# A change to a kernel

A Trainium2 kernel in raw Bass. Each change is traced through the code before it is run; then its result is given, and at the end why.

## The inputs

The reference program's inputs, by name, type and shape:

~~~text
L0_attn_x: float32 [32, 256, 128]
L0_attn_Wq: float32 [128, 128]
L0_attn_bq: float32 [128]
L0_attn_Wk: float32 [128, 128]
L0_attn_bk: float32 [128]
L0_attn_Wv: float32 [128, 128]
L0_attn_bv: float32 [128]
L0_attn_Wo: float32 [128, 128]
L0_attn_bo: float32 [128]
L0_attn_Er: float32 [256, 8]
L0_ffn_weights: float32 [128, 128]
L0_ffn_scale: float32 [128]
L0_ffn_bias: float32 [128]
L1_attn_w_qkv: float32 [128, 3072]
L1_attn_w_out: float32 [1024, 128]
L1_attn_b_out: float32 [128]
L1_attn_w_th: float32 [16, 16]
L1_ffn_gate_w: float32 [8, 128]
L1_ffn_expert_w: float32 [8, 128, 128]
L2_attn_W_qkv: float32 [384, 128]
L2_ffn_Wr: float32 [128, 16]
L2_ffn_Wg: float32 [16, 128, 64]
L2_ffn_Wu: float32 [16, 128, 64]
L2_ffn_Wd: float32 [16, 64, 128]
L2_ffn_Sg: float32 [128, 128]
L2_ffn_Su: float32 [128, 128]
L2_ffn_Sd: float32 [128, 128]
L3_attn_w_qkv: float32 [128, 384]
L3_attn_b_qkv: float32 [384]
L3_attn_w_out: float32 [128, 128]
L3_attn_b_out: float32 [128]
L3_ffn_w_gate: int32 [384, 128]
L3_ffn_w_up: int32 [384, 128]
L3_ffn_w_down: int32 [128, 384]
~~~

## The kernel

This version passes the check below. Parts that the changes do not touch are left out, as marked.

~~~python
from contextlib import ExitStack
import numpy as np
import concourse.bass as bass
from concourse import mybir
F32 = mybir.dt.float32
BF16 = mybir.dt.bfloat16
I32 = mybir.dt.int32
ALU = mybir.AluOpType
ACT = mybir.ActivationFunctionType
AX = mybir.AxisListType
P = 128
S = 256
# ... lines 13 to 62 left out
    at, cols, parts = {}, 0, []
# ... lines 64 to 67 left out
        at[name] = (cols, a.shape[1])
# ... lines 69 to 72 left out
class Signal:
    def __init__(self, nc, name, per=1):
        self.sem, self.per = nc.alloc_semaphore(name=name), per
    def at(self, t, k):
        return t * self.per + k
# ... lines 78 to 87 left out
def network(nc, ins, out):
# ... lines 89 to 92 left out
    with ctx:
# ... lines 94 to 130 left out
        with nc.cleanup_on_exit():
            stored = Signal(nc, "stored")
# ... lines 133 to 140 left out
def setup(nc, ins, g):
    wt, const, bias_row, ones_row, col, c = (g[k] for k in ("wt", "const", "bias_row", "ones_row", "col", "c"))
    bank, wqx, er_win, mix, wd2, x_all = (g[k] for k in ("bank", "wqx", "er_win", "mix", "wd2", "x_all"))
    with ExitStack() as ctx:
# ... lines 145 to 156 left out
        loaded, x_in, prepared, turned, moved, chain = (Signal(nc, n) for n in (
            "loaded", "x_in", "prepared", "turned", "moved", "chain"))
        small_ps, er_ready, shifted = (Signal(nc, n) for n in ("small_ps", "er_ready", "shifted"))
# ... lines 160 to 258 left out
                        h = par * 8 + hp
                        did(dve.tensor_copy(wqx[:, hp, 64 * par:64 * par + 64].rearrange("p (i d) -> p i d", d=DK),
                                            wt[:, WQ0:WQ0 + 1, DK * h:DK * h + DK].broadcast_to([P, 8, DK])))
                settle()
                dve.memset(half_ident[0:1, 0:1], 0.5).then_inc(moved.sem, 1)
                dve.wait_ge(small_ps.sem, 2)
                dve.tensor_copy(er_rev[:, :], bank[6][:, :]).then_inc(er_ready.sem, 1)
            @block.tensor
            def _(pe):
                pe.wait_ge(prepared.sem, 1)
                for b in range(7):
                    lo, hi = 4 * b, min(4 * b + 4, NWT)
                    for k in range(lo, hi):
                        rows = 8 if k == GW1 else P
                        last = pe.transpose(bank[b][:, (k - lo) * P:(k - lo) * P + rows], raw[0:rows, k, :],
                                            c("ident")[0:rows, 0:rows])
                    last.then_inc(turned.sem, 1)
                pe.matmul(bank[7][:, 0:HEADS], c("spread_heads")[0:HEADS, :], thT[:, :], start=True, stop=True).then_inc(small_ps.sem, 1)
                pe.wait_ge(moved.sem, 1)
                for t in range(2):
                    last = pe.matmul(bank[6][:, :], er_rep[:, t, :, :].rearrange("p h d -> p (h d)"), back[:, t, :],
                                     start=(t == 0), stop=(t == 1))
                last.then_inc(small_ps.sem, 1)
def x_tiles(g, t, n):
    return g["x_all"][:, bass.ds(t * (n * P), n * P)].rearrange("p (k d) -> p k d", d=P)
def norm_parts(nc, sb, pre, n):
    return {
        "n": n, "stats": sb(pre + "stats", [P, n, 6]), "mv": sb(pre + "mv", [P, n, 2]), "apart": sb(pre + "apart", [P, n]), "mean": sb(pre + "mean", [P, n]), "var": sb(pre + "var", [P, n]),
        "power": sb(pre + "power", [P, n]), "rstd": sb(pre + "rstd", [P, n]), "xn": sb(pre + "xn", [P, n, P]),
        "var_ready": Signal(nc, pre + "var_ready"), "rstd_ready": Signal(nc, pre + "rstd_ready"),
        "xn_ready": Signal(nc, pre + "xn_ready", n), "steps": Signal(nc, pre + "norm_steps", n + 5), "power_set": Signal(nc, pre + "power_set"),
    }
def norm_stats(dve, g, ln, t):
    n, x = ln["n"], x_tiles(g, t, ln["n"])
    ch = Chain(dve, ln["steps"], t)
    for k in range(n):
        ch.did(dve.bn_stats(ln["stats"][:, k, :], x[:, k, :]))
    ch.settle()
    ch.did(dve.tensor_tensor(ln["mv"][:, :, 0:2], ln["stats"][:, :, 1:3], ln["stats"][:, :, 4:6], ALU.add))
    ch.did(dve.tensor_tensor(ln["apart"][:, :], ln["stats"][:, :, 1], ln["stats"][:, :, 4], ALU.subtract))
    ch.settle()
    ch.did(dve.tensor_scalar(ln["mean"][:, :], ln["mv"][:, :, 0], 0.5, None, ALU.mult))
    ch.did(dve.tensor_tensor(ln["apart"][:, :], ln["apart"][:, :], ln["apart"][:, :], ALU.mult))
    ch.settle()
    ch.did(dve.scalar_tensor_tensor(out=ln["var"][:, :], in0=ln["apart"][:, :], scalar=P / 4, in1=ln["mv"][:, :, 1], op0=ALU.mult, op1=ALU.add))
    ch.settle()
    ch.end()
    dve.tensor_scalar(ln["var"][:, :], ln["var"][:, :], 1.0 / P, EPS, ALU.mult, ALU.add).then_inc(ln["var_ready"].sem, 1)
def norm_apply(dve, g, ln, t):
    n, x = ln["n"], x_tiles(g, t, ln["n"])
    dve.wait_ge(ln["rstd_ready"].sem, ln["rstd_ready"].at(t, 1))
    for k in range(n):
        dve.tensor_scalar(ln["xn"][:, k, :], x[:, k, :], ln["mean"][:, k:k + 1], ln["rstd"][:, k:k + 1],
                          ALU.subtract, ALU.mult).then_inc(ln["xn_ready"].sem, 1)
def norm_vector(dve, g, ln, t):
    norm_stats(dve, g, ln, t)
    norm_apply(dve, g, ln, t)
def norm_pool(pool, ln, t):
    pool.wait_ge(ln["var_ready"].sem, ln["var_ready"].at(t, 1))
    pool.tensor_tensor(ln["rstd"][:, :], ln["var"][:, :], ln["power"][:, :], ALU.pow).then_inc(ln["rstd_ready"].sem, 1)
def norm_pool_setup(pool, ln):
    pool.memset(ln["power"][:, :], -0.5).then_inc(ln["power_set"].sem, 1)
    pool.wait_ge(ln["power_set"].sem, 1)
def turn_tokens(pe, g, ln, ps, signal, t):
    for k in range(ln["n"]):
        pe.wait_ge(ln["xn_ready"].sem, ln["xn_ready"].at(t, k + 1))
        last = pe.transpose(ps[:, k * P:(k + 1) * P], ln["xn"][:, k, :], g["c"]("ident"))
    last.then_inc(signal.sem, 1)
def add_bias(pe, g, out, row, stop):
    return pe.matmul(out, g["ones_row"][:, :], g["bias_row"][:, row * P:(row + 1) * P], start=False, stop=stop)
def each_turn(eng, n, turn):
    if n > 1:
        with eng.Fori(0, n - 1) as t:
            turn(t, t + 1)
    turn(n - 1, None)
def ffn0(nc, g, NB, pre):
    N = 4
    with ExitStack() as ctx:
        sb = lambda name, shape, dt=F32: ctx.enter_context(nc.sbuf_tensor(name, shape, dt))
        ln = norm_parts(nc, sb, pre, N)
# ... lines 339 to 344 stand in the diff
            @block.vector
            def _(dve):
                def turn(t, nxt):
# ... lines 348 to 362 stand in the diff
            def _(pool):
                norm_pool_setup(pool, ln)
                with pool.Fori(0, turns) as t:
                    norm_pool(pool, ln, t)
            @block.scalar
            def _(act):
                with act.Fori(0, turns) as t:
                    act.wait_ge(xT_ps.sem, xT_ps.at(t, 1))
                    act.copy(xT[:, :], turned[:, :]).then_inc(xT_ready.sem, 1)
            @block.tensor
# ... lines 373 to 378 stand in the diff
                    last.then_inc(y_ps.sem, 1)
                    if nxt is not None:
                        turn_tokens(pe, g, ln, turned, xT_ps, nxt)
                turn_tokens(pe, g, ln, turned, xT_ps, 0)
                each_turn(pe, turns, turn)
def ffn1(nc, g, NB, pre):
    N, E = 4, 8
    SPREAD, OWN = 6, 4
    with ExitStack() as ctx:
        sb = lambda name, shape, dt=F32: ctx.enter_context(nc.sbuf_tensor(name, shape, dt))
        ln = norm_parts(nc, sb, pre, N)
        xT_new = sb(pre + "xT_new", [P, N * P])
        xT = sb(pre + "xT", [P, N * P])
        score = sb(pre + "score", [P, N, E])
        key = sb(pre + "key", [P, N, E])
        chosen = sb(pre + "chosen", [P, N, 2 * E])
        best = sb(pre + "best", [P, N])
        choice = sb(pre + "choice", [2 * E, N * P], BF16)
        rows = sb(pre + "rows", [2 * E, E * P], BF16)
        own = sb(pre + "own", [P, OWN, N * P])
        names = ("xT_ps", "xT_ready", "adopted", "gate_ps", "routed", "choice_ps", "choice_ready", "rows_ready", "cleared", "added")
        s = {n: Signal(nc, pre + n) for n in names}
        spread_ps, own_ready, own_used = (Signal(nc, pre + n, E) for n in ("spread_ps", "own_ready", "own_used"))
        routing = Signal(nc, pre + "routing", 6)
        misc, acc, spread_b = g["bank"][0], g["bank"][1], g["bank"][2:2 + SPREAD]
        turns = NB * 2 // N
        c = g["c"]
        with nc.Block() as block:
            @block.vector
            def _(dve):
                def route(t):
                    ch = Chain(dve, routing, t)
                    dve.wait_ge(s["gate_ps"].sem, s["gate_ps"].at(t, 1))
                    ch.did(dve.tensor_copy(score[:, :, :], misc[:, 0:N * E].rearrange("p (k e) -> p k e", e=E)))
                    ch.settle()
                    first_largest(dve, ch, score, best, key, chosen[:, :, 0:E], c("rank8"), N, E)
                    ch.end()
                    dve.nop().then_inc(s["routed"].sem, 1)
                def choice_in(t):
                    dve.wait_ge(s["choice_ps"].sem, s["choice_ps"].at(t, 1))
                    dve.tensor_copy(choice[:, :], misc[0:2 * E, :]).then_inc(s["choice_ready"].sem, 1)
                def turn(t, nxt):
                    dve.wait_ge(s["adopted"].sem, s["adopted"].at(t, 1))
                    for e in range(E):
                        dve.wait_ge(spread_ps.sem, spread_ps.at(t, e + 1))
                        if e >= OWN:
                            dve.wait_ge(own_used.sem, own_used.at(t, e - OWN + 1))
                        dve.tensor_tensor(own[:, e % OWN, :], spread_b[e % SPREAD][:, :], xT[:, :], ALU.mult).then_inc(own_ready.sem, 1)
                        if nxt is not None:
                            if e == 0:
                                norm_stats(dve, g, ln, nxt)
                            if e == 1:
                                norm_apply(dve, g, ln, nxt)
                            if e == 5:
                                route(nxt)
                    if nxt is not None:
                        choice_in(nxt)
                    dve.wait_ge(own_used.sem, own_used.at(t, E))
                    x = x_tiles(g, t, N)
                    dve.tensor_tensor(x, acc[:, :].rearrange("p (k d) -> p k d", d=P), x, ALU.add).then_inc(s["added"].sem, 1)
                dve.nop().then_inc(s["added"].sem, 1)
                dve.memset(chosen[:, :, :], 0.0).then_inc(s["cleared"].sem, 1)
                dve.tensor_copy(rows[:, :].rearrange("p (e d) -> p e d", d=P),
                                c("ident")[0:2 * E, 0:E].unsqueeze(2).broadcast_to([2 * E, E, P])).then_inc(s["rows_ready"].sem, 1)
                norm_vector(dve, g, ln, 0)
                dve.wait_ge(s["cleared"].sem, 1)
                route(0)
                choice_in(0)
                each_turn(dve, turns, turn)
            @block.gpsimd
            def _(pool):
                norm_pool_setup(pool, ln)
                with pool.Fori(0, turns) as t:
                    norm_pool(pool, ln, t)
            @block.scalar
            def _(act):
                def x_in(t):
                    act.wait_ge(s["xT_ps"].sem, s["xT_ps"].at(t, 1))
                    act.copy(xT_new[:, :], misc[:, :]).then_inc(s["xT_ready"].sem, 1)
                def adopt(t):
# ... lines 459 to 469 left out
            def _(pe):
# ... lines 471 to 484 left out
                def turn(t, nxt):
# ... lines 486 to 488 left out
                    for e in range(E):
# ... lines 490 to 498 left out
                        if nxt is not None:
                            if e == 2:
                                turn_tokens(pe, g, ln, misc, s["xT_ps"], nxt)
# ... lines 502 to 506 left out
                turn_tokens(pe, g, ln, misc, s["xT_ps"], 0)
# ... lines 508 to 523 left out
def ffn2(nc, g, NB, pre):
# ... lines 525 to 527 left out
    with ExitStack() as ctx:
        sb = lambda name, shape, dt=F32: ctx.enter_context(nc.sbuf_tensor(name, shape, dt))
        ln = norm_parts(nc, sb, pre, N)
# ... lines 531 to 549 left out
        names = ("xT_ps", "xT_ready", "adopted", "logit_ps", "shifted", "exped", "weight_ready", "split", "wT_ps", "wT_ready", "pick_ready", "cleared")
        s = {n: Signal(nc, pre + n) for n in names}
        pair_ps, tanhed, gated, hid_used = (Signal(nc, pre + n, NP) for n in ("pair_ps", "tanhed", "gated", "hid_used"))
        share_ready, hid_ready = Signal(nc, pre + "share_ready", NP - 1), Signal(nc, pre + "hid_ready", NP - 1)
        chain = Signal(nc, pre + "chain", NP)
        routing = Signal(nc, pre + "routing", 1 + 3 + 5 + 1 + 5 + 1)
        splitting = Signal(nc, pre + "splitting", 5)
        added = Signal(nc, pre + "added")
# ... lines 558 to 562 left out
        with nc.Block() as block:
            @block.vector
            def _(dve):
# ... lines 566 to 606 left out
                def turn(t, nxt):
# ... lines 608 to 610 left out
                    for j in range(NP):
# ... lines 612 to 618 left out
                        if nxt is not None:
                            if j == 0:
                                norm_stats(dve, g, ln, nxt)
                            if j == 1:
                                norm_apply(dve, g, ln, nxt)
# ... lines 624 to 639 left out
                dve.nop().then_inc(added.sem, 1)
# ... lines 641 to 666 left out
            def _(act):
                def x_in(t):
                    act.wait_ge(s["xT_ps"].sem, s["xT_ps"].at(t, 1))
# ... lines 670 to 698 left out
            def _(pe):
# ... lines 700 to 720 left out
                def turn(t, nxt):
                    pe.wait_ge(s["adopted"].sem, s["adopted"].at(t, 1))
                    pe.wait_ge(s["wT_ready"].sem, s["wT_ready"].at(t, 1))
                    for j in range(NP):
# ... lines 725 to 737 left out
                        if nxt is not None:
                            if j == 2:
                                turn_tokens(pe, g, ln, misc, s["xT_ps"], nxt)
# ... lines 741 to 747 left out
                turn_tokens(pe, g, ln, misc, s["xT_ps"], 0)
# ... lines 749 to 751 left out
def ffn3(nc, g, NB, pre):
    N, NH = 4, 3
    with ExitStack() as ctx:
        sb = lambda name, shape, dt=F32: ctx.enter_context(nc.sbuf_tensor(name, shape, dt))
        ln = norm_parts(nc, sb, pre, N)
# ... lines 757 to 759 left out
        xT_ps, xT_ready = Signal(nc, pre + "xT_ps"), Signal(nc, pre + "xT_ready")
        part_ps, tanhed, hid_ready, down_ps = (Signal(nc, pre + n, NH) for n in ("part_ps", "tanhed", "hid_ready", "down_ps"))
        chain = Signal(nc, pre + "chain", NH)
        added = Signal(nc, pre + "added")
# ... lines 764 to 766 left out
        with nc.Block() as block:
            @block.vector
            def _(dve):
                def turn(t, nxt):
                    ch = Chain(dve, chain, t)
                    for j in range(NH):
# ... lines 773 to 778 left out
                        if nxt is not None and j == 0:
                            norm_apply(dve, g, ln, nxt)
# ... lines 781 to 784 left out
                dve.nop().then_inc(added.sem, 1)
# ... lines 786 to 793 left out
            def _(act):
                def x_in(t):
                    act.wait_ge(xT_ps.sem, xT_ps.at(t, 1))
# ... lines 797 to 806 left out
            def _(pe):
                def turn(t, nxt):
# ... lines 809 to 812 left out
                    if nxt is not None:
                        turn_tokens(pe, g, ln, misc, xT_ps, nxt)
# ... lines 815 to 821 left out
                turn_tokens(pe, g, ln, misc, xT_ps, 0)
                each_turn(pe, turns, turn)
def att2(nc, g, NB, pre):
    N = 2
    with ExitStack() as ctx:
        sb = lambda name, shape, dt=F32: ctx.enter_context(nc.sbuf_tensor(name, shape, dt))
        ln = norm_parts(nc, sb, pre, N)
# ... lines 829 to 836 left out
        names = ("xT_ps", "xT_ready", "qk_ps", "qk_ready", "v_ps", "v_ready", "score_ps", "low_ready", "exped", "probT_ps", "probT_ready", "out_ps")
        s = {n: Signal(nc, pre + n, 2 if n == "exped" else 1) for n in names}
        chain = Signal(nc, pre + "chain", 3)
        turned, qk_b, v_b, score_b, probT_b, out_b = g["bank"][0:6]
        with nc.Block() as block:
            @block.vector
            def _(dve):
# ... lines 844 to 846 left out
                def turn(t, nxt):
# ... lines 848 to 850 left out
                    if nxt is not None:
                        norm_stats(dve, g, ln, nxt)
                        norm_apply(dve, g, ln, nxt)
# ... lines 854 to 873 left out
            def _(act):
                def x_in(t):
                    act.wait_ge(s["xT_ps"].sem, s["xT_ps"].at(t, 1))
# ... lines 877 to 894 left out
            def _(pe):
# ... lines 896 to 908 left out
                def turn(t, nxt):
# ... lines 910 to 914 left out
                    if nxt is not None:
                        turn_tokens(pe, g, ln, turned, s["xT_ps"], nxt)
# ... lines 917 to 925 left out
                turn_tokens(pe, g, ln, turned, s["xT_ps"], 0)
# ... lines 927 to 929 left out
def att0(nc, g, NB, pre):
    N, U, R = 2, S // 8, S // 16
    with ExitStack() as ctx:
        sb = lambda name, shape, dt=F32: ctx.enter_context(nc.sbuf_tensor(name, shape, dt))
        ln = norm_parts(nc, sb, pre, N)
# ... lines 935 to 946 left out
        s = {n: Signal(nc, pre + n) for n in ("xT_ps", "xT_ready", "proj_ps", "q_ready", "k_ready", "v_ready",
                                              "o_ps", "oT_ready", "out_ps", "cleared", "added")}
        qx_ps, qx_read, heads_ready = Signal(nc, pre + "qx_ps", 4), Signal(nc, pre + "qx_read", 4), Signal(nc, pre + "heads_ready", 4)
        score_ps, low_ready, inverted, normed, probT_ps, moved_act, moved_dve = (Signal(nc, pre + n, R) for n in (
            "score_ps", "low_ready", "inverted", "normed", "probT_ps", "moved_act", "moved_dve"))
        exped = Signal(nc, pre + "exped", 2 * R)
# ... lines 953 to 961 left out
        with nc.Block() as block:
            @block.vector
            def _(dve):
# ... lines 965 to 982 left out
                def turn(t, nxt):
                    for r in range(R + 2):
# ... lines 985 to 1002 left out
                        if nxt is not None:
                            if r == 1:
                                norm_stats(dve, g, ln, nxt)
                            if r == 2:
                                norm_apply(dve, g, ln, nxt)
# ... lines 1008 to 1042 left out
            def _(act):
                def x_in(t):
                    act.wait_ge(s["xT_ps"].sem, s["xT_ps"].at(t, 1))
# ... lines 1046 to 1077 left out
            def _(pe):
# ... lines 1079 to 1115 left out
                def turn(t, nxt):
                    scores(t, 1)
                    for r in range(R):
# ... lines 1119 to 1125 left out
                        if nxt is not None:
                            if r == 4:
                                turn_tokens(pe, g, ln, turned, s["xT_ps"], nxt)
# ... lines 1129 to 1147 left out
                turn_tokens(pe, g, ln, turned, s["xT_ps"], 0)
# ... lines 1149 to 1153 left out
def att3(nc, g, NB, pre):
    N = 2
    with ExitStack() as ctx:
        sb = lambda name, shape, dt=F32: ctx.enter_context(nc.sbuf_tensor(name, shape, dt))
        ln = norm_parts(nc, sb, pre, N)
# ... lines 1159 to 1173 left out
        s = {n: Signal(nc, pre + n) for n in ("xT_ps", "xT_ready", "qk_ps", "lin_ready", "exped", "part_ready", "swapped", "feat_ready", "swap_ps", "rot_ready",
                                              "v_ps", "v_ready", "oT_ready", "out_ps", "cleared")}
        pick_ready, q_ready = Signal(nc, pre + "pick_ready", 8), Signal(nc, pre + "q_ready", 2)
        den_ps, num_ps, logged, inverted, w_ready, w_used = (Signal(nc, pre + n, HEADS) for n in (
            "den_ps", "num_ps", "logged", "inverted", "w_ready", "w_used"))
        refined = Signal(nc, pre + "refined", 2 * HEADS)
        added = Signal(nc, pre + "added")
# ... lines 1181 to 1185 left out
        with nc.Block() as block:
            @block.vector
            def _(dve):
# ... lines 1189 to 1197 left out
                def turn(t, nxt):
                    for h in range(HEADS):
# ... lines 1200 to 1210 left out
                        if nxt is not None:
                            if h == 0:
                                norm_stats(dve, g, ln, nxt)
                            if h == 2:
                                norm_apply(dve, g, ln, nxt)
# ... lines 1216 to 1262 left out
            def _(act):
                def x_in(t):
                    act.wait_ge(s["xT_ps"].sem, s["xT_ps"].at(t, 1))
# ... lines 1266 to 1309 left out
            def _(pe):
# ... lines 1311 to 1342 left out
                def turn(t, nxt):
                    pe.wait_ge(s["v_ready"].sem, s["v_ready"].at(t, 1))
                    for h in range(HEADS):
# ... lines 1346 to 1350 left out
                        if nxt is not None:
                            if h == 3:
                                turn_tokens(pe, g, ln, turned, s["xT_ps"], nxt)
# ... lines 1354 to 1365 left out
                turn_tokens(pe, g, ln, turned, s["xT_ps"], 0)
# ... lines 1367 to 1370 left out
def att1(nc, g, NB, pre):
# ... lines 1372 to 1374 left out
    with ExitStack() as ctx:
        sb = lambda name, shape, dt=F32: ctx.enter_context(nc.sbuf_tensor(name, shape, dt))
        ln = norm_parts(nc, sb, pre, N)
# ... lines 1378 to 1389 left out
        s = {n: Signal(nc, pre + n) for n in ("xT_ps", "xT_ready", "first_ps", "first_ready", "out_ps", "cleared", "out_read")}
        q_ps, q_act, q_dve = (Signal(nc, pre + n, G // 2) for n in ("q_ps", "q_act", "q_dve"))
        k_ps, k_ready = Signal(nc, pre + "k_ps", G), Signal(nc, pre + "k_ready", G)
        v_ps, v_act, v_dve, score_ps, masked_ready, low_ready, moved_ready, exped, prob_ready, pv_ps, oT_ready = (
            Signal(nc, pre + n, B) for n in ("v_ps", "v_act", "v_dve", "score_ps", "masked_ready", "low_ready", "moved_ready",
                                             "exped", "prob_ready", "pv_ps", "oT_ready"))
        mix_ps, mixed_ready = Signal(nc, pre + "mix_ps", 2 * B), Signal(nc, pre + "mixed_ready", 2 * B)
        chain = Signal(nc, pre + "chain", 2 * B + 1)
# ... lines 1398 to 1406 left out
        with nc.Block() as block:
            @block.vector
            def _(dve):
# ... lines 1410 to 1415 left out
                def turn(t, nxt):
                    ch = Chain(dve, chain, t)
                    for b in range(B):
# ... lines 1419 to 1429 left out
                        if nxt is not None and b == 1:
                            norm_apply(dve, g, ln, nxt)
# ... lines 1432 to 1471 left out
            def _(act):
                def x_in(t):
                    act.wait_ge(s["xT_ps"].sem, s["xT_ps"].at(t, 1))
# ... lines 1475 to 1527 left out
            def _(pe):
# ... lines 1529 to 1588 left out
                def turn(t, nxt):
                    for b in range(B):
                        if b + 1 < B:
                            values_and_scores(t, b + 1)
                        if nxt is not None and b == 2:
                            turn_tokens(pe, g, ln, turned, s["xT_ps"], nxt)
# ... lines 1595 to 1617 left out
                turn_tokens(pe, g, ln, turned, s["xT_ps"], 0)
# ... lines 1619 to 1645 left out
~~~

## The check

Each version is built for the chip and then run in the instruction-level simulator with its race detector on. The run must end, and the outputs must be finite and agree with the reference within bounds. A version can fail by a data race, a semaphore race, a deadlock, NaN or inf, wrong values, a read of memory that it has not written, or a refusal by the build. The simulator fills memory that was never written with NaN and refuses most reads of bytes that still belong to an earlier tile.

## Change 1, to the kernel above

~~~diff
--- before.py
+++ after.py
@@ -339,6 +339,7 @@
         xT = sb(pre + "xT", [P, N * P])
         y = sb(pre + "y", [P, N, P])
         xT_ps, xT_ready, y_ps, chain = Signal(nc, pre + "xT_ps"), Signal(nc, pre + "xT_ready"), Signal(nc, pre + "y_ps"), Signal(nc, pre + "chain", 2)
+        bank_free = Signal(nc, pre + "bank_free")
         turned, prod = g["bank"][0], g["bank"][1]
         turns = NB * 2 // N
         with nc.Block() as block:
@@ -348,15 +349,16 @@
                     ch = Chain(dve, chain, t)
                     if nxt is not None:
                         norm_stats(dve, g, ln, nxt)
+                        norm_apply(dve, g, ln, nxt)
                     dve.wait_ge(y_ps.sem, y_ps.at(t, 1))
                     ch.did(dve.tensor_scalar(y[:, :, :], prod[:, :].rearrange("p (k d) -> p k d", d=P), 100.0, -100.0, ALU.min, ALU.max))
-                    if nxt is not None:
-                        norm_apply(dve, g, ln, nxt)
                     ch.settle()
+                    dve.nop().then_inc(bank_free.sem, 1)
                     x = x_tiles(g, t, N)
                     ch.did(dve.scalar_tensor_tensor(out=x, in0=y[:, :, :], scalar=0.5, in1=x, op0=ALU.mult, op1=ALU.add))
                     ch.settle()
                     ch.end()
+                dve.nop().then_inc(bank_free.sem, 1)
                 norm_vector(dve, g, ln, 0)
                 each_turn(dve, turns, turn)
             @block.gpsimd
@@ -373,6 +375,7 @@
             def _(pe):
                 def turn(t, nxt):
                     pe.wait_ge(xT_ready.sem, xT_ready.at(t, 1))
+                    pe.wait_ge(bank_free.sem, bank_free.at(t, 1))
                     for k in range(N):
                         pe.matmul(prod[:, k * P:(k + 1) * P], xT[:, k * P:(k + 1) * P], g["wt"][:, WF0, :], start=True, stop=False)
                         last = add_bias(pe, g, prod[:, k * P:(k + 1) * P], B_F0, True)
~~~

### Trace

1. The diff in order.
 - Hunk 1 allocates a semaphore `bank_free`, one increment per turn.
 - Hunk 2, inside the vector `turn`: `norm_apply(dve, g, ln, nxt)` moves above `dve.wait_ge(y_ps.sem, y_ps.at(t, 1))`. It reads x, `mean` and `rstd`, and writes `xn`. A nop incrementing `bank_free` follows the first `ch.settle()`.
 - Still hunk 2, before the loop: one more nop increments `bank_free` ahead of `norm_vector`.
 - Hunk 3, tensor `turn`: `pe.wait_ge(bank_free.sem, bank_free.at(t, 1))` stands before the matmuls into `prod`, bank 1.

2. `bank_free` counts. `at(t, 1)` is t + 1. Turn 0 needs 1, given by the nop before the loop. Turn 1 needs 2, given in vector turn 0 after the settle. The last turn T-1 needs T: one initial increment plus T-1 turns. The vector engine's final increment brings T + 1, which no printed wait needs. All increments come from one queue, so no two sources can meet one wait.

3. Does `bank_free` still protect bank 1? Previously the vector engine read `prod` before it issued `norm_apply(nxt)`, and the next matmuls lay behind `xn_ready` and `xT_ready`. With the move, `xn_ready` for t+1 no longer follows the read of `prod`. The replacement nop is a sequencer instruction, so its increment does not itself prove completion. The body of `Chain` is left out, but `ch.did(...)` followed by `ch.settle()` is its use for a dependency: the very next op reads the `y` just written. Given that wait, the read of bank 1 has ended before the nop, and hunk 3 holds the matmuls of t+1.

4. Is a cycle possible? Vector turn t waits `y_ps` = t+1, which the tensor engine gives after `xT_ready` and `bank_free` = t+1. That `bank_free` value comes from vector turn t-1 or the initial nop. `norm_apply(nxt)` waits only on `rstd_ready`, given by Pool from `var_ready`, which `norm_stats(nxt)` has just incremented. Every wait points to earlier work, so there is no deadlock.

5. Waits removed from in front of the moved block. `norm_apply(nxt)` used to follow `y_ps` of turn t. That increment sits on the last bias matmul of tensor turn t, which the tensor engine issues after `turn_tokens` for t. The Trainium skill's TensorE page says matmuls start and complete in program order, and a transpose is a matmul, so `y_ps` proved that the reads of `xn` for t had finished. The question is what proves it now.

6. First trip. `norm_vector(dve, g, ln, 0)` writes `xn[:, 0..3, :]` and brings `xn_ready` to 4. The tensor engine runs `turn_tokens(..., 0)`: waits of 1, 2, 3, 4, each followed by `pe.transpose(..., ln["xn"][:, k, :], ...)`. Meanwhile vector turn 0 with nxt = 1 runs `norm_stats`, then waits `rstd_ready` = 2, which comes from Pool. It then writes `xn[:, 0, :]` through `xn[:, 3, :]` again. `xn` is one buffer, `[P, n, P]`, with no second slot. None of those vector waits is raised by the tensor engine or by the scalar engine's copy. The transposes of tile 0 and the overwrites for tile 1 are therefore unordered.

7. Middle trip, t = 1. Vector turn 0 waited `y_ps` = 1, which precedes `turn_tokens` for tile 1 on the tensor queue. Vector turn 1 then writes `xn` for tile 2 before its wait for `y_ps` = 2. The transposes of tile 1 have nothing that orders them before that write. `bank_free` runs from vector to tensor, so it cannot help. On the last trip nxt is None and nothing is written.

8. Does `xn_ready` close it? It orders the write of tile t before the read of tile t, only in that direction. The reverse order, read before the next write, had `y_ps` as its sole printed carrier.

9. Other places. `turned`, bank 0, is still guarded by `xT_ready` ahead of `turn_tokens(nxt)`. `rstd` and `mean` keep their order against `norm_apply`: `norm_stats(nxt)` already preceded `norm_apply(nxt)`. x for nxt is another token tile than the one turn t updates. The nops carry no operands, and `NB` is set in unseen lines; the fault needs at least two turns, which the `Fori` in `each_turn` suggests.

10. Weighing: `bank_free` covers `prod`, but `xn` has lost its write-after-read guard on every turn with a successor. Mixed values would depend on timing; the lack of order holds on every schedule. The forecast is a data race on `xn` between vector writes and tensor reads.

Verdict before the run: it fails with a data race (chance of passing: 4 in 100).

### Result

The version failed with a data race.

~~~text
RaceCondition: Single-core race (core 0)
WRITE(ffn0_0_xn) without proper synchronization with prior op READ(ffn0_0_xn) which is PE instruction #30, but this WRITE is only synchronized with PE instructions through #29.
Prior Instruction I-398 :  PE Matmult wait:S[ffn0_0_xn_ready]>=1 out=[dt.float32@bank0_set:[[512, 128], [1, 128]]] in=[dt.float32@const_set:[[3556, 128], [1, 128]], dt.float32@ffn0_0_xn_set:[[512, 128], [1, 128]]] start_tensor_calc=True stop_tensor_calc=True is_transpose=True tile_size=(128, 128) tile_position=(0, 0) 
Current Instruction I-337 : DVE TensorScalarPtr wait:S[ffn0_0_rstd_ready]>=R[DVE_tmp_334] out=[dt.float32@ffn0_0_xn_set:[[512, 128], [1, 128]]] in=[dt.float32@x_all_set:R[DVE_tmp_291][[8192, 128], [1, 128]], dt.float32@ffn0_0_mean_set:[[4, 128], [1, 1]], dt.float32@ffn0_0_rstd_set:[[4, 128], [1, 1]]] op0=AluOpType.subtract reverse0=False op1=AluOpType.mult reverse1=False apply_transpose=False is_tensor_scalar_addr=False is_scalar_tensor_tensor=False is_tensor_tensor_scan=False negate_second_output=False  update:S[ffn0_0_xn_ready]++1
~~~

## Trying a fix

Steps 5 and 6 found this: transpose I-398 (PE #30) reads `ffn0_0_xn`, TensorScalarPtr I-337 overwrites it, ordered only through PE #29. The moved `norm_apply` needs proof that tile t's transposes ended; `xT_ps` at t + 1, set on the last one, supplies it without waiting for `y_ps`.

~~~diff
--- before.py
+++ after.py
@@ -350,4 +350,5 @@
                     if nxt is not None:
                         norm_stats(dve, g, ln, nxt)
+                        dve.wait_ge(xT_ps.sem, xT_ps.at(t, 1))
                         norm_apply(dve, g, ln, nxt)
                     dve.wait_ge(y_ps.sem, y_ps.at(t, 1))
~~~

The last transpose of tile t brings `xT_ps` to t + 1, and all four finish in program order, so the overwrite follows them. The next `xT_ps` increment needs `xn_ready` of the next tile, which follows the new wait, so there is no semaphore race. Those transposes were queued without needing this vector turn, so no cycle forms. The left-out `Chain` body, on which the `bank_free` nop rests, is the remaining risk, and likely a small one. Chance of passing: 93 in 100.

The patched version passed the check.

The run confirms that the wait orders the overwrite of `xn` behind the transposes of tile t, with no semaphore race or deadlock; the patched version was not run on a chip. It cures the fault. `norm_apply` stays ahead of the `y_ps` wait. The one wait holds all four of its writes until the last transpose of tile t, although each write needs only the transpose of its own slice to have finished. The `bank_free` hunks passed only together with the patch, so none is proven alone.

## Why change 1 failed

A buffer with one slot may be rewritten only after a wait, or a chain of waits, that proves the other engine's reads of the rewritten bytes finished; the check's race detector applies this rule. Before the change the `y_ps` wait carried that proof, because the Trainium skill's TensorE page says that matmuls complete in program order.

A chip could be harmed: the skill's architecture page calls unsynchronised access to the same memory a real hazard. A late transpose could read the next tile's values (not run).

The trace in hindsight. The forecast was right, and steps 5 and 6 decided it. Recounted, `bank_free.at(t, 1)` is t + 1, met by the initial nop plus one from each of the t earlier turns, and the last total is T + 1, as step 2 has it. Step 3 leans on the left-out `Chain`, that `settle()` waits for the read of `prod`; the patched version keeps those nops and passes, which settles that doubt for the check. The deadlock question of step 4 is settled the same way.

To carry over. When a write to a single buffer is moved above a wait, list every order that wait carried, including the other engine's finished reads of that buffer; a new semaphore for one buffer, here the bank, does not replace it for another unless a wait on it also proves those reads finished.
